# Attention residual tiles spread over more of the score run-ahead, and the rotary sum split by q and k so that q transposes start earlier

A Trainium2 kernel in raw Bass, reviewed for correctness before it was run.

## The reference

~~~python
import numpy as np
import jax
import jax.numpy as jnp
def _softmax(x, axis=-1):
    return jax.nn.softmax(x, axis=axis)
def _gelu(x):
    return jax.nn.gelu(x, approximate=True)
def _silu(x):
    return jax.nn.silu(x)
def _sigmoid(x):
    return jax.nn.sigmoid(x)
def _layernorm(x, axis=-1, eps=1e-05):
    m = jnp.mean(x, axis=axis, keepdims=True)
    v = jnp.var(x, axis=axis, keepdims=True)
    return (x - m) / jnp.sqrt(v + eps)
def _scatter_add(tgt, idx, src, axis=0):
    return tgt.at[idx].add(src)
def _segment_sum(src, seg, n):
    return jax.ops.segment_sum(src, seg, n)
kernel_name = 'mk_adaln_d1_jaxref_r4_333435'
def setup_inputs(seed: int=0):
    np.random.seed(seed)
    _w = jnp.asarray
    def _L0_attn_setup():
        import math
        import jax, jax.numpy as jnp
        import numpy as np
        PI = math.pi
        PHI = (1 + math.sqrt(5)) / 2
        B, T, D, H = (4, 256, 256, 16)
        DH = D // H
        def _chamber_beta_init(n_heads, layer_depth=0.5):
            lo = layer_depth * 0.5
            hi = 0.5 + layer_depth * 0.5
            frac = np.arange(n_heads) / max(n_heads - 1, 1)
            depth = lo + frac * (hi - lo)
            return (0.5 + 0.2 * (1.0 - 2.0 * depth)).astype(np.float32)
        key = jax.random.key(seed)
        ks = jax.random.split(key, 10)
        s = 0.02
        x = jax.random.normal(ks[0], (B, T, D), dtype=jnp.float32)
        Wa = jax.random.normal(ks[1], (D, H), jnp.float32) * s
        ba = jnp.zeros((H,), jnp.float32)
        We = jax.random.normal(ks[2], (D, H), jnp.float32) * s
        be = jnp.zeros((H,), jnp.float32)
        Wi = jax.random.normal(ks[3], (D, D), jnp.float32) * s
        Wo = jax.random.normal(ks[4], (D, D), jnp.float32) * s
        Wv = jax.random.normal(ks[5], (D, D), jnp.float32) * s
        Wout = jax.random.normal(ks[6], (D, D), jnp.float32) * s
        chi = jnp.ones((H,), jnp.float32)
        beta_p = jnp.asarray(_chamber_beta_init(H))
        iv_p = jnp.full((H,), 0.5, jnp.float32)
        ov_p = jnp.full((H,), 0.5, jnp.float32)
        return {'x': x, 'Wa': Wa, 'ba': ba, 'We': We, 'be': be, 'Wi': Wi, 'Wo': Wo, 'Wv': Wv, 'Wout': Wout, 'chi': chi, 'beta_p': beta_p, 'iv_p': iv_p, 'ov_p': ov_p}
    _L0_attn_in = _L0_attn_setup()
    def _L0_ffn_setup():
        import jax, jax.numpy as jnp
        import numpy as np
        DIM = 256
        DEPTH = 2
        HEADS = 8
        DIM_HEAD = 64
        WINDOW = 128
        INNER = HEADS * DIM_HEAD
        HID = int(DIM * 4 * 2 / 3)
        B, N = (2, 2048)
        QK_SCALE = 8.0
        def shift_token(t):
            t1, t2 = jnp.split(t, 2, axis=-1)
            t2 = jnp.pad(t2, ((0, 0), (1, 0), (0, 0)))[:, :-1]
            return jnp.concatenate([t1, t2], axis=-1)
        def l2norm(t):
            return t / jnp.clip(jnp.linalg.norm(t, axis=-1, keepdims=True), 1e-12)
        def rotate_half(x):
            x1, x2 = jnp.split(x, 2, axis=-1)
            return jnp.concatenate([-x2, x1], axis=-1)
        def rotary_xpos(q, k):
            n = q.shape[-2]
            half_idx = jnp.arange(0, DIM_HEAD, 2, dtype=jnp.float32)
            inv_freq = 1.0 / 10000.0 ** (half_idx / DIM_HEAD)
            t = jnp.arange(n, dtype=jnp.float32)
            freqs = t[:, None] * inv_freq[None, :]
            freqs = jnp.concatenate([freqs, freqs], axis=-1)
            base = (half_idx + 0.4 * DIM_HEAD) / (1.4 * DIM_HEAD)
            power = (t - n // 2) / float(WINDOW // 2)
            scale = base[None, :] ** power[:, None]
            scale = jnp.concatenate([scale, scale], axis=-1)
            cos, sin = (jnp.cos(freqs), jnp.sin(freqs))
            q = q * cos * scale + rotate_half(q) * sin * scale
            k = k * cos / scale + rotate_half(k) * sin / scale
            return (q, k)
        def local_attention(q, k, v):
            b, h, n, d = q.shape
            w = n // WINDOW
            bq = q.reshape(b, h, w, WINDOW, d) * QK_SCALE
            bk = k.reshape(b, h, w, WINDOW, d)
            bv = v.reshape(b, h, w, WINDOW, d)
            def look_around(t):
                p = jnp.pad(t, ((0, 0), (0, 0), (1, 0), (0, 0), (0, 0)))
                return jnp.concatenate([p[:, :, :w], p[:, :, 1:]], axis=3)
            bk, bv = (look_around(bk), look_around(bv))
            bt = jnp.arange(n).reshape(w, WINDOW)
            btp = jnp.pad(bt, ((1, 0), (0, 0)), constant_values=-1)
            btk = jnp.concatenate([btp[:w], btp[1:]], axis=1)
            sim = jnp.einsum('bhwid,bhwjd->bhwij', bq, bk)
            i = bt[:, :, None]
            j = btk[:, None, :]
            mask = (i < j) | (i > j + WINDOW) | (j == -1)
            sim = jnp.where(mask, -jnp.finfo(sim.dtype).max, sim)
            attn = jax.nn.softmax(sim, axis=-1)
            out = jnp.einsum('bhwij,bhwjd->bhwid', attn, bv)
            return out.reshape(b, h, n, d)
        def _layer(x, wqkv, qs, ksc, wo, lg, lb, w1, b1, w2, b2):
            b, n, _ = x.shape
            h = shift_token(x)
            qkv = h @ wqkv
            q, k, v = jnp.split(qkv, 3, axis=-1)
            to_heads = lambda t: t.reshape(b, n, HEADS, DIM_HEAD).transpose(0, 2, 1, 3)
            q, k, v = (to_heads(q), to_heads(k), to_heads(v))
            q = l2norm(q) * qs
            k = l2norm(k) * ksc
            q, k = rotary_xpos(q, k)
            o = local_attention(q, k, v)
            o = o.transpose(0, 2, 1, 3).reshape(b, n, INNER)
            x = x + o @ wo
            h = shift_token(x)
            mu = h.mean(-1, keepdims=True)
            var = h.var(-1, keepdims=True)
            h = (h - mu) / jnp.sqrt(var + 1e-05) * lg + lb
            h = h @ w1 + b1
            a, g = jnp.split(h, 2, axis=-1)
            h = a * jax.nn.gelu(g, approximate=False)
            x = x + h @ w2 + b2
            return x
        key = jax.random.key(seed)
        ks = jax.random.split(key, 6)
        return {'x': jax.random.normal(ks[0], (B, N, DIM), jnp.float32), 'wqkv': jax.random.normal(ks[1], (DEPTH, DIM, 3 * INNER), jnp.float32) * 0.02, 'q_scale': jnp.ones((DEPTH, DIM_HEAD), jnp.float32), 'k_scale': jnp.ones((DEPTH, DIM_HEAD), jnp.float32), 'wo': jax.random.normal(ks[2], (DEPTH, INNER, DIM), jnp.float32) * 0.02, 'ln_g': jnp.ones((DEPTH, DIM), jnp.float32), 'ln_b': jnp.zeros((DEPTH, DIM), jnp.float32), 'w1': jax.random.normal(ks[3], (DEPTH, DIM, 2 * HID), jnp.float32) * 0.02, 'b1': jnp.zeros((DEPTH, 2 * HID), jnp.float32), 'w2': jax.random.normal(ks[4], (DEPTH, HID, DIM), jnp.float32) * 0.02, 'b2': jnp.zeros((DEPTH, DIM), jnp.float32)}
    _L0_ffn_in = _L0_ffn_setup()
    _L0_c = _w((lambda *s: np.random.randn(*s).astype(np.float32) * 0.05)(8, 256))
    _L0_wmod = _w((lambda *s: np.random.randn(*s).astype(np.float32) * 0.05)(256, 6 * 256) * 256 ** (-0.5))
    _d = {'L0_attn_x': _L0_attn_in['x'], 'L0_attn_Wa': _L0_attn_in['Wa'], 'L0_attn_ba': _L0_attn_in['ba'], 'L0_attn_We': _L0_attn_in['We'], 'L0_attn_be': _L0_attn_in['be'], 'L0_attn_Wi': _L0_attn_in['Wi'], 'L0_attn_Wo': _L0_attn_in['Wo'], 'L0_attn_Wv': _L0_attn_in['Wv'], 'L0_attn_Wout': _L0_attn_in['Wout'], 'L0_attn_chi': _L0_attn_in['chi'], 'L0_attn_beta_p': _L0_attn_in['beta_p'], 'L0_attn_iv_p': _L0_attn_in['iv_p'], 'L0_attn_ov_p': _L0_attn_in['ov_p'], 'L0_ffn_wqkv': _L0_ffn_in['wqkv'], 'L0_ffn_q_scale': _L0_ffn_in['q_scale'], 'L0_ffn_k_scale': _L0_ffn_in['k_scale'], 'L0_ffn_wo': _L0_ffn_in['wo'], 'L0_ffn_ln_g': _L0_ffn_in['ln_g'], 'L0_ffn_ln_b': _L0_ffn_in['ln_b'], 'L0_ffn_w1': _L0_ffn_in['w1'], 'L0_ffn_b1': _L0_ffn_in['b1'], 'L0_ffn_w2': _L0_ffn_in['w2'], 'L0_ffn_b2': _L0_ffn_in['b2'], 'L0_c': _L0_c, 'L0_wmod': _L0_wmod}
    _x0 = _d['L0_attn_x']
    _d['L0_attn_x'] = jax.random.normal(jax.random.fold_in(jax.random.key(seed), 1), (8, 1024, 256), dtype=_x0.dtype)
    del _x0
    return _d
def reference(L0_attn_x, L0_attn_Wa, L0_attn_ba, L0_attn_We, L0_attn_be, L0_attn_Wi, L0_attn_Wo, L0_attn_Wv, L0_attn_Wout, L0_attn_chi, L0_attn_beta_p, L0_attn_iv_p, L0_attn_ov_p, L0_ffn_wqkv, L0_ffn_q_scale, L0_ffn_k_scale, L0_ffn_wo, L0_ffn_ln_g, L0_ffn_ln_b, L0_ffn_w1, L0_ffn_b1, L0_ffn_w2, L0_ffn_b2, L0_c, L0_wmod):
    def _L0_attn_ref(x, Wa, ba, We, be, Wi, Wo, Wv, Wout, chi, beta_p, iv_p, ov_p):
        import math
        import jax, jax.numpy as jnp
        import numpy as np
        PI = math.pi
        PHI = (1 + math.sqrt(5)) / 2
        B, T, D, H = (4, 256, 256, 16)
        DH = D // H
        def _chamber_beta_init(n_heads, layer_depth=0.5):
            lo = layer_depth * 0.5
            hi = 0.5 + layer_depth * 0.5
            frac = np.arange(n_heads) / max(n_heads - 1, 1)
            depth = lo + frac * (hi - lo)
            return (0.5 + 0.2 * (1.0 - 2.0 * depth)).astype(np.float32)
        Bb, Tt, Dd = x.shape
        Hh = Wa.shape[1]
        dh = Dd // Hh
        scale = math.sqrt(dh)
        aperture = jax.nn.sigmoid(x @ Wa + ba)
        expression = jax.nn.sigmoid(x @ We + be)
        inner = (x @ Wi).reshape(Bb, Tt, Hh, dh).transpose(0, 2, 1, 3)
        outer = (x @ Wo).reshape(Bb, Tt, Hh, dh).transpose(0, 2, 1, 3)
        alignment = jnp.einsum('bhqd,bhkd->bhqk', inner, outer) / scale
        attn_align = jax.nn.softmax(alignment, axis=-1)
        attn = attn_align * aperture.transpose(0, 2, 1)[..., :, None] * expression.transpose(0, 2, 1)[..., None, :]
        attn = attn / (attn.sum(axis=-1, keepdims=True) + 1e-08)
        v = (x @ Wv).reshape(Bb, Tt, Hh, dh).transpose(0, 2, 1, 3)
        converged = jnp.einsum('bhqk,bhkd->bhqd', attn, v)
        beta = jax.nn.sigmoid(beta_p)[None, :, None, None]
        iv = jax.nn.sigmoid(iv_p)[None, :, None, None]
        ov = jax.nn.sigmoid(ov_p)[None, :, None, None]
        angle = PI * beta
        ca, sa = (jnp.cos(angle), jnp.sin(angle))
        x_in = converged * iv
        half = dh // 2
        xr, xi = (x_in[..., :half], x_in[..., half:])
        chambered = jnp.concatenate([xr * ca - xi * sa, xr * sa + xi * ca], axis=-1) * ov
        rotated = chambered * jnp.tanh(chi)[None, :, None, None]
        combined = rotated.transpose(0, 2, 1, 3).reshape(Bb, Tt, Dd)
        return combined @ Wout
    def _L0_ffn_ref(x, wqkv, q_scale, k_scale, wo, ln_g, ln_b, w1, b1, w2, b2):
        import jax, jax.numpy as jnp
        import numpy as np
        DIM = 256
        DEPTH = 2
        HEADS = 8
        DIM_HEAD = 64
        WINDOW = 128
        INNER = HEADS * DIM_HEAD
        HID = int(DIM * 4 * 2 / 3)
        B, N = (2, 2048)
        QK_SCALE = 8.0
        def shift_token(t):
            t1, t2 = jnp.split(t, 2, axis=-1)
            t2 = jnp.pad(t2, ((0, 0), (1, 0), (0, 0)))[:, :-1]
            return jnp.concatenate([t1, t2], axis=-1)
        def l2norm(t):
            return t / jnp.clip(jnp.linalg.norm(t, axis=-1, keepdims=True), 1e-12)
        def rotate_half(x):
            x1, x2 = jnp.split(x, 2, axis=-1)
            return jnp.concatenate([-x2, x1], axis=-1)
        def rotary_xpos(q, k):
            n = q.shape[-2]
            half_idx = jnp.arange(0, DIM_HEAD, 2, dtype=jnp.float32)
            inv_freq = 1.0 / 10000.0 ** (half_idx / DIM_HEAD)
            t = jnp.arange(n, dtype=jnp.float32)
            freqs = t[:, None] * inv_freq[None, :]
            freqs = jnp.concatenate([freqs, freqs], axis=-1)
            base = (half_idx + 0.4 * DIM_HEAD) / (1.4 * DIM_HEAD)
            power = (t - n // 2) / float(WINDOW // 2)
            scale = base[None, :] ** power[:, None]
            scale = jnp.concatenate([scale, scale], axis=-1)
            cos, sin = (jnp.cos(freqs), jnp.sin(freqs))
            q = q * cos * scale + rotate_half(q) * sin * scale
            k = k * cos / scale + rotate_half(k) * sin / scale
            return (q, k)
        def local_attention(q, k, v):
            b, h, n, d = q.shape
            w = n // WINDOW
            bq = q.reshape(b, h, w, WINDOW, d) * QK_SCALE
            bk = k.reshape(b, h, w, WINDOW, d)
            bv = v.reshape(b, h, w, WINDOW, d)
            def look_around(t):
                p = jnp.pad(t, ((0, 0), (0, 0), (1, 0), (0, 0), (0, 0)))
                return jnp.concatenate([p[:, :, :w], p[:, :, 1:]], axis=3)
            bk, bv = (look_around(bk), look_around(bv))
            bt = jnp.arange(n).reshape(w, WINDOW)
            btp = jnp.pad(bt, ((1, 0), (0, 0)), constant_values=-1)
            btk = jnp.concatenate([btp[:w], btp[1:]], axis=1)
            sim = jnp.einsum('bhwid,bhwjd->bhwij', bq, bk)
            i = bt[:, :, None]
            j = btk[:, None, :]
            mask = (i < j) | (i > j + WINDOW) | (j == -1)
            sim = jnp.where(mask, -jnp.finfo(sim.dtype).max, sim)
            attn = jax.nn.softmax(sim, axis=-1)
            out = jnp.einsum('bhwij,bhwjd->bhwid', attn, bv)
            return out.reshape(b, h, n, d)
        def _layer(x, wqkv, qs, ksc, wo, lg, lb, w1, b1, w2, b2):
            b, n, _ = x.shape
            h = shift_token(x)
            qkv = h @ wqkv
            q, k, v = jnp.split(qkv, 3, axis=-1)
            to_heads = lambda t: t.reshape(b, n, HEADS, DIM_HEAD).transpose(0, 2, 1, 3)
            q, k, v = (to_heads(q), to_heads(k), to_heads(v))
            q = l2norm(q) * qs
            k = l2norm(k) * ksc
            q, k = rotary_xpos(q, k)
            o = local_attention(q, k, v)
            o = o.transpose(0, 2, 1, 3).reshape(b, n, INNER)
            x = x + o @ wo
            h = shift_token(x)
            mu = h.mean(-1, keepdims=True)
            var = h.var(-1, keepdims=True)
            h = (h - mu) / jnp.sqrt(var + 1e-05) * lg + lb
            h = h @ w1 + b1
            a, g = jnp.split(h, 2, axis=-1)
            h = a * jax.nn.gelu(g, approximate=False)
            x = x + h @ w2 + b2
            return x
        for l in range(DEPTH):
            x = _layer(x, wqkv[l], q_scale[l], k_scale[l], wo[l], ln_g[l], ln_b[l], w1[l], b1[l], w2[l], b2[l])
        return x
    x = L0_attn_x
    mod = (_silu(L0_c) @ L0_wmod).reshape(L0_c.shape[0], 6, 1, -1)
    sa, ca, ga, sb, cb, gb = (mod[:, 0], mod[:, 1], mod[:, 2], mod[:, 3], mod[:, 4], mod[:, 5])
    ga = (2 * (ga >= 0) - 1) * jnp.maximum(jnp.abs(ga), 0.25)
    gb = (2 * (gb >= 0) - 1) * jnp.maximum(jnp.abs(gb), 0.25)
    h = _layernorm(x, axis=-1) * (1 + ca) + sa
    x = x + ga * _L0_attn_ref(h, L0_attn_Wa, L0_attn_ba, L0_attn_We, L0_attn_be, L0_attn_Wi, L0_attn_Wo, L0_attn_Wv, L0_attn_Wout, L0_attn_chi, L0_attn_beta_p, L0_attn_iv_p, L0_attn_ov_p)
    h = _layernorm(x, axis=-1) * (1 + cb) + sb
    x = x + gb * _L0_ffn_ref(h, L0_ffn_wqkv, L0_ffn_q_scale, L0_ffn_k_scale, L0_ffn_wo, L0_ffn_ln_g, L0_ffn_ln_b, L0_ffn_w1, L0_ffn_b1, L0_ffn_w2, L0_ffn_b2)
    return x
_drawn_inputs = setup_inputs
def setup_inputs(seed=0):
    import zlib
    import numpy as np
    out = dict(_drawn_inputs(seed))
    spreads = {'L0_attn_ba': (0.0, 2.0),
     'L0_attn_be': (0.0, 0.8),
     'L0_attn_chi': (1.0, 0.6),
     'L0_attn_iv_p': (0.5, 0.6),
     'L0_attn_ov_p': (0.5, 0.6),
     'L0_ffn_q_scale': (1.0, 0.6),
     'L0_ffn_k_scale': (1.0, 0.6),
     'L0_ffn_ln_g': (1.0, 0.6),
     'L0_ffn_ln_b': (0.0, 0.8),
     'L0_ffn_b1': (0.0, 0.8),
     'L0_ffn_b2': (0.0, 0.449)}
    factors = {'L0_attn_Wa': 64.0,
     'L0_attn_We': 8.0,
     'L0_attn_Wi': 8.0,
     'L0_attn_Wo': 8.0,
     'L0_attn_Wv': 8.0,
     'L0_attn_Wout': 8.0,
     'L0_attn_beta_p': 8.0,
     'L0_ffn_wqkv': 6.941,
     'L0_ffn_wo': 6.823,
     'L0_ffn_w1': 4.768,
     'L0_ffn_w2': 4.748}
    for name, (base, spread) in spreads.items():
        noise = np.random.default_rng([zlib.crc32(name.encode()), seed]).standard_normal(out[name].shape)
        drawn = base * np.exp(spread * noise) if base else spread * noise
        out[name] = jnp.asarray(drawn.astype(out[name].dtype))
    for name, factor in factors.items():
        out[name] = (out[name] * factor).astype(out[name].dtype)
    return out
~~~

## The kernel before

This version passed the check below.

Parts that the change does not touch are left out, as marked.

~~~python
from contextlib import ExitStack
import numpy as np
import concourse.bass as bass
from concourse import mybir
F32 = mybir.dt.float32
BF16 = mybir.dt.bfloat16
ALU = mybir.AluOpType
ACT = mybir.ActivationFunctionType
AX = mybir.AxisListType
P = 128
B, T, D = 8, 1024, 256
NT = T // P
DC = D // P
HALF = 512
NH = T // HALF
H, DH = 16, 16
G = 4
NG = H // G
PART = 3
PAIRS_Q = (0, 0, 0, 1, 1, 2)
PAIRS_K = (0, 1, 2, 0, 1, 0)
KS = DH * len(PAIRS_Q)
NU = NG * NH
TU = G * NT // NH
MU = TU * NH
BLOCKS = 8
LN1_ALL = 2 + NT
AHEAD = MU + 12
NEXT = -(-(NU * MU - AHEAD) // 4)
CV_BANKS = (4, 5, 0, 1)
STATS = 4 * NT + 6
STACK_IN = 16 * 2 * len(PAIRS_Q)
VW = 32
NEA = 2 * H
PAIRS = B // 2
LAYERS, LH, LD = 2, 8, 64
INNER = LH * LD
HID = 682
FC = -(-HID // P)
FR = HID - (FC - 1) * P
LN_EPS = 1e-5
MASKED = -1e25
FREE = 1
SET_SILU, SET_ANGLE, SET_MOD, SET_ALL, ID_ALL = 3, 7, 23, 37, 7
def build(nc, x, Wa, ba, We, be, Wi, Wo, Wv, Wout, Wout_sw, head_vec, sgn, wqkv, q_scale, k_scale,
          wo, ln_g, ln_b, w1, b1, w2, b2, c, wmod, rope, mask, out):
    mod_d = nc.dram_tensor("mod_d", (B, 6 * D), F32, kind="Internal").ap()
    tab_d = nc.dram_tensor("tab_d", (NT, P, LAYERS * 4 * LD), F32, kind="Internal").ap()
    x1_d = nc.dram_tensor("x1_d", (B, T, D), F32, kind="Internal").ap()
    parts_d = nc.dram_tensor("parts_d", (2, PART, D, T), BF16, kind="Internal").ap()
    ctx = ExitStack()
    with ctx:
        def sem(name):
            return ctx.enter_context(nc.semaphore(name))
        def res(name, shape, dt=F32):
            return ctx.enter_context(nc.sbuf_tensor(name, shape, dt))
# ... lines 57 to 63 left out
        bias_ea = res("bias_ea", [P, NEA])
        wqkv_sb = res("wqkv_sb", [P, LAYERS, DC, 3 * INNER])
        wo_sb = res("wo_sb", [P, LAYERS, INNER // P, D])
        w1_sb = res("w1_sb", [P, LAYERS, DC, 2 * HID])
        w2_sb = res("w2_sb", [P, LAYERS, FC, D])
# ... lines 69 to 72 left out
        def nested(stack):
            return lambda name, shape, dt=F32: stack.enter_context(nc.sbuf_tensor(name, shape, dt))
# ... lines 75 to 114 left out
        with ExitStack() as scope:
# ... lines 116 to 121 left out
            S = [dict(
# ... lines 123 to 130 left out
                kT=tmp(f"kT_s{s}", [P, LAYERS, LH // 2, 2 * P]),
                v=tmp(f"v_s{s}", [P, LAYERS, 2, INNER]),
                oT=tmp(f"oT_s{s}", [P, INNER // P, P]),
                ush=tmp(f"ush_s{s}", [P, P]),
                crow=tmp(f"crow_s{s}", [1, LAYERS, P]),
# ... lines 136 to 149 left out
        psum = ctx.enter_context(nc.psum_tensor("psum", [P, 8, HALF], F32))
# ... lines 151 to 173 left out
        s_z = sem("s_z")
        s_z_exp = sem("s_z_exp")
        s_gate = sem("s_gate")
        s_stack_in = [sem(f"s_stack_in{k}") for k in range(2)]
        s_s_ps = sem("s_s_ps")
        s_max = sem("s_max")
        s_msplit = sem("s_msplit")
        s_mT_ps = sem("s_mT_ps")
        s_mrow = sem("s_mrow")
        s_m_in = [sem(f"s_m_in{k}") for k in range(2)]
        s_vg = sem("s_vg")
        s_st_ps = sem("s_st_ps")
        s_exp = sem("s_exp")
        s_pv = sem("s_pv")
        s_osb = sem("s_osb")
        s_oT_ps = sem("s_oT_ps")
        s_den = sem("s_den")
        s_conv = sem("s_conv")
        s_cvT_ps = sem("s_cvT_ps")
        s_cvT = [sem(f"s_cvT_{e}") for e in ("act", "dve")]
        s_att_ps = sem("s_att_ps")
        s_x1 = sem("s_x1")
        s_xr_in = sem("s_xr_in")
        s_x1_out = sem("s_x1_out")
        s_xs0_in = sem("s_xs0_in")
        s_xs_in = sem("s_xs_in")
        s_tab_in = sem("s_tab_in")
        s_zero = sem("s_zero")
        for s in range(2):
            S[s].update({"s_" + n: sem(f"s{s}_{n}") for n in (
                "mask_in ln0_ag ln0_rs ln0 uT_ps carry uT qkv sq vev ssum "
                "rn rope kn qkT_ps qz kT s_ps sm exp rz pn pT_ps pT o_ps oT kvprev "
                "wo_ps u1 sh_ps sh ub ln_ag ln_rs hl hl_ps hlT g_ps gelu act w2_ps u2 "
                "oo out").split()})
        X, Y = S
        def half(l, it, do, prev=True):
            before = (1 - l, it - 1 if l == 0 else it)
            for step in ("Xw2 Ys2 XuT Ys3 Xq01 Yp Xq2a Ywoa Ywob Xt Ysh Xq2b Xs0 Xs1 Xs2 Yh Xs3 Yw1a Yw1b "
                         "Xp | Yw2 Xwoa YuT Xwob Yq0a Xsh Yq0b Yq2a Xh Yq2b Xw1a Yt Xw1b Ys0 Ys1").split():
                if step == "|":
                    prev, before = True, (l, it)
                elif step[0] == "X":
                    do(step[1:], X, l, it)
                elif prev:
                    do(step[1:], Y, *before)
        def windows(eng, step):
            def pair(i, more):
                with eng.Fori(1, NT - 1) as t:
                    step(i, t, i * NT + t)
                step(i, NT - 1, i * NT + (NT - 1))
                if more:
                    step(i + 1, 0, i * NT + NT)
            with eng.Fori(0, PAIRS - 1) as i:
                pair(i, True)
            pair(PAIRS - 1, False)
        def is_window(t, n):
            return isinstance(t, int) and t == n
        def interleave(score, tile, rows):
            steps = [*range(DC), "add"]
            for t in range(5):
                tile(t, steps)
            later = [(t, step) for t in range(5, NT) for step in steps]
            for q in range(AHEAD):
                if q == MU + 4:
                    rows()
                score(q)
                if 5 <= q < 5 + 2 * len(later) and q % 2:
                    t, step = later[(q - 5) // 2]
                    tile(t, [step])
        block = ctx.enter_context(nc.Block())
        loads = [0, 0]
        @block.sync
        def _(sp):
            def load(dst, src):
                loads[0] += 1
                sp.dma_start(dst, src).then_inc(s_wts, 16)
            def load_f(dst, src):
                loads[1] += 1
                sp.dma_start(dst, src).then_inc(s_wf, 16)
            def x_load(dst, b):
                return sp.dma_start(dst[:].unsqueeze(1), x.rearrange("b (t p) d -> p b t d", p=P)[:, bass.ds(b, 1)])
            x_load(hn, 0).then_inc(s_x_in, 16)
            with nc.allow_non_contiguous_dma("small set-up vectors"):
                for k in range(DC):
                    load(cT[:, k, :], c.rearrange("b (k p) -> k p b", p=P)[k])
                load(wmod_sb[:], wmod.rearrange("(k p) n -> p k n", p=P))
                load(hv[:], head_vec)
                load(sgnc[:], sgn)
                load(wout_sb[:, 0], Wout.rearrange("(k p) n -> p k n", p=P))
                load(wout_sb[:, 1], Wout_sw.rearrange("(k p) n -> p k n", p=P))
                load(rope_sb[:], rope)
                for l in range(LAYERS):
                    for n, v in ((0, q_scale), (1, k_scale)):
                        load(scl[:, l, n, :], v[l].partition_broadcast(P))
                        load(scl[:, l, 2 + n, 0:LD // 2], v[l, LD // 2:LD].partition_broadcast(P))
                        load(scl[:, l, 2 + n, LD // 2:LD], v[l, 0:LD // 2].partition_broadcast(P))
                load(wi_sb[:, 0], Wi.rearrange("(k p) n -> p k n", p=P))
                load(wi_sb[:, 1], Wo.rearrange("(k p) n -> p k n", p=P))
                load(wvea[:, :, 0:D], Wv.rearrange("(k p) n -> p k n", p=P))
                load(wvea[:, :, D:D + H], We.rearrange("(k p) n -> p k n", p=P))
                load(wvea[:, :, D + H:D + NEA], Wa.rearrange("(k p) n -> p k n", p=P))
                load(bias_ea[:, 0:H], be.partition_broadcast(P))
                load(bias_ea[:, H:NEA], ba.partition_broadcast(P))
            md = mod_d.rearrange("b n -> (b n)")
            def modulation(b):
                sp.dma_start(modA[:].rearrange("p a d -> p (a d)"),
                             md[bass.ds(b * (6 * D), 3 * D)].partition_broadcast(P)).then_inc(s_mod_in, 16)
            sp.wait_ge(s_set_dve, SET_MOD)
            sp.nop(nofuse=True)
            sp.dma_start(mod_d, modsb[:]).then_inc(s_set_out, 16)
            sp.wait_ge(s_set_out, 16)
            sp.nop(nofuse=True)
            modulation(0)
            sp.wait_ge(s_set_dve, SET_ALL)
            sp.nop(nofuse=True)
            for l in range(LAYERS):
                sp.dma_start(tab_d.rearrange("t p (l n) -> l p t n", l=LAYERS)[l],
                             tabs[:, :, l].rearrange("p t a d -> p t (a d)")).then_inc(s_set_out, 16)
            sp.wait_ge(s_set_out, 16 * (1 + LAYERS))
            sp.nop(nofuse=True)
            def next_x(b):
# ... lines 295 to 390 left out
            def tables(t, it, wait):
                if wait:
                    for w in S:
                        sp.wait_ge(w["s_kn"], it * 2)
                        sp.nop(nofuse=True)
                sp.dma_start(tab[:].rearrange("p l a d -> p (l a d)"),
# ... lines 397 to 431 left out
        def _(pe):
# ... lines 433 to 520 left out
            def cv_group(b, c):
# ... lines 522 to 526 left out
                mm.then_inc(s_cvT_ps, 1)
            def out_tile(b, t, steps=range(DC)):
                if t == 0 and 0 in steps:
                    for e in range(2):
                        pe.wait_ge(s_cvT[e], b * 2 + 2)
                    pe.wait_ge(s_wga, b + 1)
                if t >= 2 and 0 in steps:
                    pe.wait_ge(s_x1, FREE + b * NT + t - 1)
                for k in (k for k in steps if k != "add"):
                    mm = pe.matmul(psum[:, 2 + t % 2, 0:D], cvT[:, k, t * P:(t + 1) * P], wga[:, k, :],
                                   start=(k == 0), stop=(k == DC - 1))
                    if k == DC - 1:
                        mm.then_inc(s_att_ps, 1)
            def start(b, last=None):
                interleave(lambda q: score_job(b, q), lambda t, steps: last is not None and out_tile(last, t, steps),
                           lambda: maxima(b, 0))
                if last is not None:
# ... lines 544 to 577 left out
                    v_done(b + 1)
                else:
                    pe.wait_ge(s_exp, b * (NU * 16) + NU * 16)
                for c in range(2, 4):
                    cv_group(b, c)
                if more:
                    start(b + 1, last=b)
                else:
                    for t in range(NT):
                        out_tile(b, t)
            for c in range(4):
                hT_group(0, c, False)
            for n in range(BLOCKS):
                for k in range(DC):
                    project(0, n, k)
            for t in range(NT):
                v_tile(0, t, False)
            v_done(0)
            start(0)
            with pe.Fori(0, B - 1) as b:
                batch(b, True)
            batch(B - 1, False)
            def w2_block(w, l, n):
                bk = w["bk"]
                hid = w["pT"][:].rearrange("p h k n -> p (h k) n")
                pe.wait_ge(w["s_act"], n * FC + FC)
                for cc in range(FC):
                    rows = P if cc < FC - 1 else FR
                    mm = pe.matmul(psum[:, bk, 0:D], hid[0:rows, cc, :], w2_sb[0:rows, l, cc, :],
                                   start=(cc == 0), stop=(cc == FC - 1))
                mm.then_inc(w["s_w2_ps"], 1)
            def blk(name, w, l, it, prev=True):
                n, bk = it * 2 + l, w["bk"]
                if name == "w2":
                    if prev:
                        w2_block(w, 1 - l, n - 1)
                elif name == "uT":
                    src = w["u0"] if l == 0 else w["u"]
                    if l == 0:
                        pe.wait_ge(w["s_ln0"], it * 3 + 3)
                    if l == 1 or prev:
                        pe.wait_ge(w["s_u2"], n)
                    for k in range(DC):
                        mm = pe.transpose(psum[:, bk, k * P:(k + 1) * P], src[:, k * P:(k + 1) * P], ident[:])
                    mm.then_inc(w["s_uT_ps"], 1)
                elif name in ("q01", "q0a", "q0b", "q2a", "q2b"):
                    if name in ("q01", "q0a"):
                        pe.wait_ge(w["s_uT"], n + 1)
                    steps = [(m, k) for m in range(3) for k in range(DC)]
                    steps = {"q01": steps[:2 * DC], "q0a": steps[:1], "q0b": steps[1:2 * DC],
                             "q2a": steps[2 * DC:-1], "q2b": steps[-1:]}[name]
                    for m, k in steps:
                        mm = pe.matmul(psum[:, bk + m, :], w["uT"][:, l, k * (P + 1):k * (P + 1) + P],
                                       wqkv_sb[:, l, k, m * INNER:(m + 1) * INNER],
                                       start=(k == 0), stop=(k == DC - 1))
                    if name not in ("q0a", "q2a"):
                        mm.then_inc(w["s_qkv"], 1)
                elif name == "t":
                    qk = w["big"][:].rearrange("p h n -> p (h n)")
                    pe.wait_ge(w["s_kn"], n + 1)
                    for m in range(2 * INNER // P):
                        mm = pe.transpose(psum[:, bk + m // 4, (m % 4) * P:(m % 4 + 1) * P],
                                          qk[:, m * P:(m + 1) * P], ident[:])
                        if m % 4 == 3:
                            mm.then_inc(w["s_qkT_ps"], 1)
                elif name in ("s0", "s1", "s2", "s3"):
                    if name == "s0":
                        pe.wait_ge(w["s_qz"], n + 1)
                        pe.wait_ge(w["s_kT"], n + 1)
                    if name == "s2":
                        pe.wait_ge(w["s_vev"], n + 1)
                    for h in (2 * int(name[1]), 2 * int(name[1]) + 1):
                        mm = pe.matmul(psum[:, bk + h // 2, (h % 2) * 2 * P:(h % 2 + 1) * 2 * P], w["qz"][:, h, :],
                                       w["kT"][:, l, h // 2, :], start=True, stop=True)
                    mm.then_inc(w["s_s_ps"], 1)
                elif name == "p":
                    for h in range(LH):
                        if h % 2 == 0:
                            pe.wait_ge(w["s_pn"], n * 4 + (h // 2 + 1))
                        for kb in range(2):
                            mm = pe.transpose(psum[:, bk + h // 2, (2 * (h % 2) + kb) * P:(2 * (h % 2) + kb + 1) * P],
                                              w["big"][:, h, kb * P:(kb + 1) * P], ident[:])
                        if h % 2:
                            mm.then_inc(w["s_pT_ps"], 1)
                    for m in range(LH // 2):
                        pe.wait_ge(w["s_pT"], n * 4 + (m + 1))
                        for kb in range(2):
                            for h in (2 * m, 2 * m + 1):
                                mm = pe.matmul(psum[(h % 2) * LD:(h % 2 + 1) * LD, bk, m * P:(m + 1) * P],
                                               w["v"][:, l, kb, h * LD:(h + 1) * LD], w["pT"][:, h, kb, :],
                                               start=(kb == 0), stop=(kb == 1))
                    mm.then_inc(w["s_o_ps"], 1)
                elif name in ("woa", "wob"):
                    if name == "woa":
                        pe.wait_ge(w["s_oT"], n + 1)
                    half_k = INNER // P // 2
                    for k in range(half_k) if name == "woa" else range(half_k, 2 * half_k):
                        mm = pe.matmul(psum[:, bk + 1, 0:D], w["oT"][:, k, :], wo_sb[:, l, k, :],
                                       start=(k == 0), stop=(k == INNER // P - 1))
                    if name == "wob":
                        mm.then_inc(w["s_wo_ps"], 1)
                elif name == "sh":
                    pe.wait_ge(w["s_u1"], n + 1)
                    pe.matmul(psum[:, bk + 2, 0:P], turned[:], w["u"][:, P:D], start=True, stop=True) \
                        .then_inc(w["s_sh_ps"], 1)
                elif name == "h":
                    pe.wait_ge(w["s_hl"], n * 2 + 2)
                    for k in range(DC):
                        mm = pe.transpose(psum[:, bk, k * P:(k + 1) * P], w["hl"][:, k * P:(k + 1) * P], ident[:])
                    mm.then_inc(w["s_hl_ps"], 1)
                elif name in ("w1a", "w1b"):
                    if name == "w1a":
                        pe.wait_ge(w["s_hlT"], n * 2 + 2)
                    for m in range(2 * FC - 2) if name == "w1a" else range(2 * FC - 2, 2 * FC):
                        cc, rows = m % FC, P if m % FC < FC - 1 else FR
                        col = (HID if m < FC else 0) + cc * P
                        for k in range(DC):
                            mm = pe.matmul(psum[0:rows, bk + 1 + m // 4, (m % 4) * P:(m % 4 + 1) * P],
                                           w1_sb[:, l, k, col:col + rows], w["hlT"][:, k, :],
                                           start=(k == 0), stop=(k == DC - 1))
                        if m % 4 == 3:
# ... lines 699 to 714 left out
        def _(act):
# ... lines 716 to 758 left out
            def blk(name, w, l, it):
                n, bk = it * 2 + l, w["bk"]
                if name == "A":
                    act.wait_ge(w["s_qkv"], n * 2 + 1)
                    act.activation(w["pT"][:].rearrange("p h k n -> p (h k n)")[:, 0:2 * INNER]
                                   .rearrange("p (a n) -> p a n", a=2), psum[:, bk:bk + 2, :], ACT.Square) \
                        .then_inc(w["s_sq"], 1)
# ... lines 766 to 834 left out
        def _(dve):
# ... lines 836 to 853 left out
            dve.wait_ge(s_set_act, 1)
            link(dve.tensor_scalar(ce[:], ce[:], 1.0, None, ALU.add))
            link(dve.reciprocal(ce[:], ce[:]))
            link(dve.tensor_tensor(cT[:], cT[:], ce[:], ALU.mult))
            assert chain[0] == SET_SILU
            dve.wait_ge(s_set_act, 3)
            link(dve.tensor_scalar(he[:, 0:3], he[:, 0:3], 1.0, None, ALU.add))
            link(dve.reciprocal(he[:, 0:3], he[:, 0:3]))
            link(dve.tensor_scalar(hc[:, 2], he[:, 0], float(np.pi), None, ALU.mult))
            link(dve.tensor_scalar(hc[:, 3], hc[:, 2], -1.0, float(np.pi / 2), ALU.mult, ALU.add))
            assert chain[0] == SET_ANGLE
            link(dve.tensor_tensor(hc[:, 0], he[:, 1], he[:, 2], ALU.mult))
# ... lines 866 to 869 left out
            for n in (1, 4):
                link(dve.tensor_scalar(modsb[:, n * D:(n + 1) * D], modsb[:, n * D:(n + 1) * D], 1.0, None, ALU.add))
            for k, n in enumerate((2, 5)):
                g = modsb[:, n * D:(n + 1) * D]
                link(dve.tensor_scalar(sg[:, k], g, 0.0, 2.0, ALU.is_ge, ALU.mult))
                link(dve.tensor_scalar(sg[:, k], sg[:, k], -1.0, None, ALU.add))
                link(dve.tensor_tensor(g, g, sg[:, k], ALU.mult))
                link(dve.tensor_scalar(g, g, 0.25, None, ALU.max))
# ... lines 878 to 882 left out
            for k in range(DC):
                link(dve.tensor_scalar(wout_sb[:, 0, k], wout_sb[:, 0, k], hc[:, 5, k:k + 1], None, ALU.mult))
                link(dve.scalar_tensor_tensor(out=wfold[:, k], in0=wout_sb[:, 1, k], scalar=hc[:, 4, k:k + 1],
                                              in1=wout_sb[:, 0, k], op0=ALU.mult, op1=ALU.add))
            for l in range(LAYERS):
                for a in range(4):
# ... lines 889 to 906 left out
            def logits(b, prev):
# ... lines 908 to 910 left out
                for t in range(NT):
                    dve.wait_ge(s_v_ps, b * NT + t + 1)
                    dve.wait_ge(s_v, b * NT + t + 1)
                    dve.tensor_tensor(zt[:, t, :], psum[:, t % 4, D:D + NEA], bias_ea[:], ALU.add).then_inc(s_z, 1)
            def gates(b):
                dve.wait_ge(s_z_exp, b + 1)
                dve.tensor_scalar(zt[:], zt[:], 1.0, None, ALU.add).then_inc(s_gate, 1)
                dve.wait_ge(s_gate, b * 3 + 1)
                dve.reciprocal(zt[:, :, 0:H], zt[:, :, 0:H]).then_inc(s_gate, 1)
# ... lines 920 to 942 left out
            def normalise(b, u):
# ... lines 944 to 950 left out
                dve.wait_ge(s_den, c0 + (u * 3 + 1))
                dve.tensor_tensor(den[:], ov[:, :, :, DH], den[:], ALU.add).then_inc(s_den, 1)
                dve.wait_ge(s_den, c0 + (u * 3 + 2))
                dve.reciprocal(den[:], den[:]).then_inc(s_den, 1)
# ... lines 955 to 958 left out
            def residual(b, t):
                if t == 0:
                    dve.wait_ge(s_xr_in, b * 16 + 16)
                dve.wait_ge(s_att_ps, b * NT + t + 1)
                dve.tensor_tensor(xr[:, t, :], psum[:, 2 + t % 2, 0:D], xr[:, t, :], ALU.add).then_inc(s_x1, 1)
            def start(b, last=None):
                def take(q):
                    maximum(b, q)
                    if q == MU - 1:
                        split(b, 0)
                interleave(take, lambda t, steps: last is not None and "add" in steps and residual(last, t),
                           lambda: rows(b, 0))
            def batch(b, more):
# ... lines 972 to 1010 left out
            dve.wait_ge(s_hn, 1)
            dve.tensor_tensor(hn[:], hn[:], modA[:, 0].unsqueeze(1).broadcast_to([P, NT, D]), ALU.add).then_inc(s_hn, 1)
            for c in range(4):
                take_hT(0, c)
# ... lines 1015 to 1018 left out
            gates(0)
            start(0)
            with dve.Fori(0, B - 1) as b:
                batch(b, True)
            batch(B - 1, False)
            def ln0(w, s, t, it):
                x1 = xs[:, s, bass.ds(t, 1), :].rearrange("p o d -> p (o d)")
                dve.bn_stats(w["x1n"][:], x1).then_inc(w["s_ln0_ag"], 1)
                dve.wait_ge(w["s_ln0_ag"], it * 2 + 1)
                dve.nop(nofuse=True)
                dve.bn_aggr(w["mv0"][:], w["x1n"][:]).then_inc(w["s_ln0_ag"], 1)
            def ln0_end(w, s, t, it):
                x1 = xs[:, s, bass.ds(t, 1), :].rearrange("p o d -> p (o d)")
                dve.wait_ge(w["s_ln0_rs"], it * 2 + 2)
                dve.tensor_scalar(w["u0"][:], x1, w["mv0"][:, 0:1], w["rs0"][:], ALU.subtract, ALU.mult).then_inc(w["s_ln0"], 1)
                dve.wait_ge(w["s_ln0"], it * 3 + 1)
                dve.tensor_tensor(w["u0"][:], w["u0"][:], modF[:, s, 1], ALU.mult).then_inc(w["s_ln0"], 1)
                dve.wait_ge(w["s_ln0"], it * 3 + 2)
                dve.tensor_tensor(w["u0"][:], w["u0"][:], modF[:, s, 0], ALU.add).then_inc(w["s_ln0"], 1)
            def finish_layer(w, l, n):
                dve.wait_ge(w["s_w2_ps"], n + 1)
                dve.wait_ge(w["s_ub"], n + 1)
                dve.tensor_tensor(w["u"][:], psum[:, w["bk"], 0:D], w["u"][:], ALU.add).then_inc(w["s_u2"], 1)
            def finish(w, s, t, it):
                x1 = xs[:, s, bass.ds(t, 1), :].rearrange("p o d -> p (o d)")
                dve.wait_ge(w["s_u2"], it * 2 + 2)
                dve.wait_ge(w["s_out"], FREE + it * 16)
                dve.tensor_tensor(w["o"][:], w["u"][:], gateF[:, s], ALU.mult).then_inc(w["s_oo"], 1)
                dve.wait_ge(w["s_oo"], it * 2 + 1)
                dve.tensor_tensor(w["o"][:], w["o"][:], x1, ALU.add).then_inc(w["s_oo"], 1)
            def blk(name, w, l, t, it, prev=True):
                n, bk = it * 2 + l, w["bk"]
                flat = w["big"][:].rearrange("p h n -> p (h n)")
                if name == "F":
                    if prev:
                        finish_layer(w, 1 - l, n - 1)
                elif name == "U":
                    uT = w["uT"][:, l]
                    dve.wait_ge(w["s_uT_ps"], n + 1)
                    dve.tensor_copy(uT[:, P + 1:P + 2], zero[:, 0:1] if is_window(t, 0) else uT[:, 2 * P + 1:2 * P + 2]) \
                        .then_inc(w["s_carry"], 1)
                    dve.wait_ge(w["s_carry"], n + 1)
                    dve.tensor_copy(uT[:, 0:2 * (P + 2)].rearrange("p (a n) -> p a n", a=2)[:, :, 0:P],
                                    psum[:, bk, 0:D].rearrange("p (a n) -> p a n", a=2)).then_inc(w["s_uT"], 1)
                elif name == "A2":
                    sq = w["pT"][:].rearrange("p h k n -> p (h k n)")[:, 0:2 * INNER].rearrange("p (h d) -> p h d", d=LD)
                    qk = psum[:, bk:bk + 2, :].rearrange("p a (h d) -> p a h d", d=LD)
                    rot = flat[:, 0:2 * INNER].rearrange("p (a h d) -> p a h d", a=2, d=LD)
                    rs = flat[:, 2 * INNER:4 * INNER].rearrange("p (a h d) -> p a h d", a=2, d=LD)
                    dve.wait_ge(s_tab_in, it * 16 + 16)
                    dve.wait_ge(w["s_sq"], n + 1)
                    dve.tensor_reduce(w["ss"][:], sq, AX.X, ALU.add).then_inc(w["s_ssum"], 1)
                    dve.tensor_tensor(rot, qk, tab[:, l, 0:2].unsqueeze(2).broadcast_to([P, 2, LH, LD]), ALU.mult) \
                        .then_inc(w["s_rope"], 1)
                    hd = LD // 2
                    for lo, hi in ((0, hd), (hd, 0)):
                        ins = dve.tensor_tensor(rs[:, :, :, lo:lo + hd], qk[:, :, :, hi:hi + hd],
                                                tab[:, l, 2:4, lo:lo + hd].unsqueeze(2).broadcast_to([P, 2, LH, hd]), ALU.mult)
                    ins.then_inc(w["s_rope"], 1)
                    dve.wait_ge(w["s_rope"], n * 3 + 2)
                    dve.tensor_tensor(flat[:, 0:2 * INNER], flat[:, 0:2 * INNER], flat[:, 2 * INNER:4 * INNER], ALU.add) \
                        .then_inc(w["s_rope"], 1)
                    dve.wait_ge(w["s_rope"], n * 3 + 3)
                    dve.wait_ge(w["s_rn"], n * 4 + 2)
                    dve.tensor_tensor(rot[:, 1], rot[:, 1], w["rn"][:, LH:2 * LH].unsqueeze(2).broadcast_to([P, LH, LD]), ALU.mult) \
                        .then_inc(w["s_kn"], 1)
                elif name == "B1":
                    dve.wait_ge(w["s_qkT_ps"], n * 2 + 2)
                    dve.wait_ge(w["s_kvprev"], FREE + it * 4)
                    dve.tensor_copy(w["kT"][:, l, :, P:2 * P], psum[:, bk + 1, :].rearrange("p (m q) -> p m q", q=P)) \
                        .then_inc(w["s_kT"], 1)
                elif name in ("B2", "B2a", "B2b", "B2c"):
                    if name == "B2":
                        dve.wait_ge(w["s_mask_in"], it * 16 + 16)
                        dve.wait_ge(w["s_rn"], n * 4 + 4)
                    for h in {"B2": range(0, 2), "B2a": range(2, 4), "B2b": range(4, 6), "B2c": range(6, 8)}[name]:
                        if h % 2 == 0:
                            dve.wait_ge(w["s_s_ps"], n * (LH // 2) + h // 2 + 1)
                            dve.nop(nofuse=True)
                        ins = dve.tensor_tensor_reduce(out=w["big"][:, h, :],
                                                       in0=psum[:, bk + h // 2, (h % 2) * 2 * P:(h % 2 + 1) * 2 * P],
                                                       in1=w["mask"][:], scale=w["rn"][:, h:h + 1], scalar=-3.4e38,
                                                       op0=ALU.add, op1=ALU.max, accum_out=w["mx"][:, h:h + 1])
                    if name in ("B2a", "B2c"):
                        a = 0 if name == "B2a" else 4
                        ins.then_inc(w["s_sm"], 1)
                        dve.wait_ge(w["s_sm"], n * 4 + (a // 2 + 1))
                        dve.tensor_scalar(w["mx"][:, a:a + 4], w["mx"][:, a:a + 4], -1.0, None, ALU.mult).then_inc(w["s_sm"], 1)
                elif name == "B3":
                    for m in range(4):
                        dve.wait_ge(w["s_exp"], n * 4 + m + 1)
                        dve.reciprocal(w["rz"][:, 2 * m:2 * m + 2], w["z"][:, 2 * m:2 * m + 2]).then_inc(w["s_rz"], 1)
                        dve.wait_ge(w["s_rz"], n * 4 + m + 1)
                        for h in (2 * m, 2 * m + 1):
                            ins = dve.tensor_scalar(w["big"][:, h, :], w["big"][:, h, :], w["rz"][:, h:h + 1], None, ALU.mult)
                        ins.then_inc(w["s_pn"], 1)
                elif name == "C1":
                    dve.wait_ge(w["s_wo_ps"], n + 1)
                    dve.tensor_tensor(w["u"][:], psum[:, bk + 1, 0:D], (w["u0"] if l == 0 else w["u"])[:], ALU.add) \
                        .then_inc(w["s_u1"], 1)
                elif name == "C2":
                    dve.wait_ge(w["s_u1"], n + 1)
                    dve.bn_stats(w["st"][:, 0, :], w["u"][:, 0:P]).then_inc(w["s_ln_ag"], 1)
                    dve.wait_ge(w["s_sh_ps"], n + 1)
                    dve.tensor_copy(w["ush"][:], psum[:, bk + 2, 0:P]).then_inc(w["s_sh"], 1)
                    dve.wait_ge(w["s_sh"], n * 3 + 1)
                    dve.tensor_copy(w["ush"][0:1, :], w["crow"][:, l]).then_inc(w["s_sh"], 1)
                    dve.wait_ge(w["s_sh"], n * 3 + 2)
                    dve.tensor_copy(w["crow"][:, l], zero[0:1, :] if is_window(t, NT - 1) else psum[0:1, bk + 2, 0:P]) \
                        .then_inc(w["s_sh"], 1)
                    dve.bn_stats(w["st"][:, 1, :], w["ush"][:]).then_inc(w["s_ln_ag"], 1)
                    dve.wait_ge(w["s_ln_ag"], n * 3 + 2)
                    dve.nop(nofuse=True)
                    dve.bn_aggr(w["mv"][:], w["st"][:].rearrange("p a n -> p (a n)")).then_inc(w["s_ln_ag"], 1)
                elif name == "C3":
                    dve.wait_ge(w["s_ln_rs"], n * 2 + 2)
                    for k, src in ((0, w["u"][:, 0:P]), (1, w["ush"][:])):
                        dve.tensor_scalar(w["hl"][:, k * P:(k + 1) * P], src, w["mv"][:, 0:1], w["rs"][:], ALU.subtract, ALU.mult) \
                            .then_inc(w["s_hl"], 1)
                elif name == "D1":
                    dve.wait_ge(w["s_hl_ps"], n + 1)
                    for k in range(DC):
                        dve.tensor_scalar(w["hlT"][:, k, :], psum[:, bk, k * P:(k + 1) * P], lnv[:, l, 0, k:k + 1],
                                          lnv[:, l, 1, k:k + 1], ALU.mult, ALU.add).then_inc(w["s_hlT"], 1)
                elif name == "D2":
                    dve.wait_ge(w["s_hl"], n * 2 + 2)
                    dve.tensor_tensor(w["u"][:], w["u"][:], b2_sb[:, l], ALU.add).then_inc(w["s_ub"], 1)
                    gl = w["pT"][:].rearrange("p h k n -> p (h k) n")
                    dve.wait_ge(w["s_gelu"], n * FC + FC)
                    dve.wait_ge(w["s_g_ps"], n * 3 + 3)
                    for cc in range(FC):
                        rows, m = (P if cc < FC - 1 else FR), FC + cc
                        dve.scalar_tensor_tensor(out=gl[0:rows, cc, :],
                                                 in0=psum[0:rows, bk + 1 + m // 4, (m % 4) * P:(m % 4 + 1) * P],
                                                 scalar=b1_sb[0:rows, l, 0, cc:cc + 1], in1=gl[0:rows, cc, :],
                                                 op0=ALU.add, op1=ALU.mult).then_inc(w["s_act"], 1)
            def turn(l, t, it, prev=True, ahead=True):
                t_before = NT - 1 if is_window(t, 0) else t - 1
# ... lines 1157 to 1230 left out
        def _(gp):
# ... lines 1232 to 1250 left out
            def norm(b):
                c0 = b * LN1_ALL
                gp.wait_ge(s_stats1, b * (2 * NT) + 2 * NT)
                gp.nop(nofuse=True)
                gp.tensor_scalar(rs1[:], mv1[:, :, 1], LN_EPS, 1.0, ALU.add, ALU.mult).then_inc(s_ln1, 1)
                gp.wait_ge(s_ln1, c0 + 1)
                gp.nop(nofuse=True)
# ... lines 1258 to 1277 left out
            def modulate(b):
# ... lines 1279 to 1283 left out
                gp.nop(nofuse=True)
                gp.tensor_tensor(hn[:], hn[:], modA[:, 0].unsqueeze(1).broadcast_to([P, NT, D]), ALU.add).then_inc(s_hn, 1)
            def values(b, g):
                if g == 0:
# ... lines 1288 to 1311 left out
            def ln0(w, it):
                gp.wait_ge(w["s_ln0_ag"], it * 2 + 2)
                gp.nop(nofuse=True)
                gp.tensor_scalar(w["rs0"][:], w["mv0"][:, 1:2], LN_EPS, 1.0, ALU.add, ALU.mult).then_inc(w["s_ln0_rs"], 1)
                gp.wait_ge(w["s_ln0_rs"], it * 2 + 1)
                gp.nop(nofuse=True)
                gp.tensor_tensor(w["rs0"][:], w["rs0"][:], neghalf[:, 0:1], ALU.pow).then_inc(w["s_ln0_rs"], 1)
            def blk(name, w, l, t, it):
# ... lines 1320 to 1340 left out
                elif name == "D":
                    gp.wait_ge(w["s_ln_ag"], n * 3 + 3)
                    gp.nop(nofuse=True)
                    gp.tensor_scalar(w["rs"][:], w["mv"][:, 1:2], LN_EPS, 1.0, ALU.add, ALU.mult).then_inc(w["s_ln_rs"], 1)
                    gp.wait_ge(w["s_ln_rs"], n * 2 + 1)
                    gp.nop(nofuse=True)
# ... lines 1347 to 1394 left out
def kernel(**inputs):
# ... lines 1396 to 1414 left out
    aps = {k: nc.dram_tensor("in_" + k, v.shape, mybir.dt.from_np(v.dtype), kind="ExternalInput").ap()
           for k, v in arrays.items()}
    aps["out"] = nc.dram_tensor("out_x", (B, T, D), F32, kind="ExternalOutput").ap()
# ... lines 1418 to 1421 left out
~~~

## The change

At the start of a batch, only two output-projection tiles of the previous batch now run before the score run-ahead. The other six are threaded through it, so the two PSUM banks they alternate between no longer hold up the first scores. In the local-attention half, the rotary add is split into a q add and a k add with separate semaphore steps. TensorE can then transpose q while VectorE still adds and normalises k.

~~~diff
--- before.py
+++ after.py
@@ -229,11 +229,11 @@
         def is_window(t, n):
             return isinstance(t, int) and t == n
         def interleave(score, tile, rows):
             steps = [*range(DC), "add"]
-            for t in range(5):
+            for t in range(2):
                 tile(t, steps)
-            later = [(t, step) for t in range(5, NT) for step in steps]
+            later = [(t, step) for t in range(2, NT) for step in steps]
             for q in range(AHEAD):
                 if q == MU + 4:
                     rows()
                 score(q)
@@ -633,10 +633,13 @@
                     if name not in ("q0a", "q2a"):
                         mm.then_inc(w["s_qkv"], 1)
                 elif name == "t":
                     qk = w["big"][:].rearrange("p h n -> p (h n)")
-                    pe.wait_ge(w["s_kn"], n + 1)
                     for m in range(2 * INNER // P):
+                        if m == 0:
+                            pe.wait_ge(w["s_rope"], n * 4 + 3)
+                        elif m == 4:
+                            pe.wait_ge(w["s_kn"], n + 1)
                         mm = pe.transpose(psum[:, bk + m // 4, (m % 4) * P:(m % 4 + 1) * P],
                                           qk[:, m * P:(m + 1) * P], ident[:])
                         if m % 4 == 3:
                             mm.then_inc(w["s_qkT_ps"], 1)
@@ -1074,12 +1077,13 @@
                     for lo, hi in ((0, hd), (hd, 0)):
                         ins = dve.tensor_tensor(rs[:, :, :, lo:lo + hd], qk[:, :, :, hi:hi + hd],
                                                 tab[:, l, 2:4, lo:lo + hd].unsqueeze(2).broadcast_to([P, 2, LH, hd]), ALU.mult)
                     ins.then_inc(w["s_rope"], 1)
-                    dve.wait_ge(w["s_rope"], n * 3 + 2)
-                    dve.tensor_tensor(flat[:, 0:2 * INNER], flat[:, 0:2 * INNER], flat[:, 2 * INNER:4 * INNER], ALU.add) \
-                        .then_inc(w["s_rope"], 1)
-                    dve.wait_ge(w["s_rope"], n * 3 + 3)
+                    dve.wait_ge(w["s_rope"], n * 4 + 2)
+                    for a in range(2):
+                        dve.tensor_tensor(flat[:, a * INNER:(a + 1) * INNER], flat[:, a * INNER:(a + 1) * INNER],
+                                          flat[:, (2 + a) * INNER:(3 + a) * INNER], ALU.add).then_inc(w["s_rope"], 1)
+                    dve.wait_ge(w["s_rope"], n * 4 + 4)
                     dve.wait_ge(w["s_rn"], n * 4 + 2)
                     dve.tensor_tensor(rot[:, 1], rot[:, 1], w["rn"][:, LH:2 * LH].unsqueeze(2).broadcast_to([P, LH, LD]), ALU.mult) \
                         .then_inc(w["s_kn"], 1)
                 elif name == "B1":
~~~

## The check

The check is the build for the chip, then a run in the instruction-level simulator with its race detector on. The run must end, and the outputs must be finite and agree with the reference within bounds. The ways it can end:

A. it passes
B. a data race: two accesses to the same memory (SBUF, PSUM or DRAM) that nothing orders, a PSUM bank conflict among them
C. a semaphore race: a wait that different increments can meet, or an increment or clear that is not ordered with a wait and can change what the wait sees
D. deadlock or hang: instructions wait on each other for ever, whether the build finds the cycle, the simulator stops, or the run times out
E. NaN or inf turns up in an output or on the way
F. wrong values: finite, but they differ from the reference by more than the check allows
G. a read of memory that was never written or still holds another tile's data, or an access out of bounds
H. the build refuses the kernel: no space, an operand or instruction that the hardware rules do not allow, or a check of the builder such as low-precision accumulation
I. the chip stops the program with an error

## The review, before the run

**Trip counts in `interleave`.** `TU = 4*8//2 = 16`, `MU = 32` and `AHEAD = 44`. `later` now has 6*3 = 18 steps. They run at odd q from 5 to 39, since the bound is 5 + 36 = 41, so all fit below 44 and the index `(q - 5) // 2` covers 0..17. PE and DVE walk the same list.

**Banks 2 and 3, `s_att_ps`, `s_x1`.** PE writes bank `2 + t % 2` and DVE's `residual` reads it. Reuse is held by `pe.wait_ge(s_x1, FREE + b * NT + t - 1)`, which needs residual t-2. For t = 2, residual 0 is in DVE's opening pair. For t = 4, PE waits at q = 17 and DVE does residual 2 after maximum 9. For t = 7, PE waits at q = 35 and residual 5 follows maximum 27. Each awaited residual precedes that point in DVE's order, so no cycle forms. The wait sits under `0 in steps`, so it fires once per tile, and step "add" issues no matmul.

**New overlap with `rows()`.** This place deserves the least trust. At q = 36 PE runs `maxima(b, 0)` between tile 7's k = 0 matmul (q = 35) and its k = 1 matmul (q = 37). Tile 7's accumulation in bank 3 is open then. Before, the tiles ended at q = 21.
- If `maxima` wrote bank 3, its start flag would clear the has_written bits that tile 7 needs (the Trainium skill, "PSUM — Partial Sum Buffer").
- Its bank is not shown. The same helper appears to serve every unit. `s_exp` counts 16 per unit against 32 score-transpose blocks, which suggests two-bank exps rotating over banks 0..3. That makes bank 3 an unlikely home for it.

**After the run-ahead.** Residual 7 now comes after maximum 39 instead of 21. The next user of banks 2 and 3 must wait for it. PE's `start` has an `if last is not None:` straight after `interleave`, the natural place for a full `s_x1` wait. Scores up to q = 39 stay inside the first two units, so they should need only the first stack. An SP wait on `s_x1` before the x1 store should therefore not block them.

**`s_rope` counts.** Each n now gives four increments: the cosine product, the second half of the swapped product, add a = 0, add a = 1. The waits are `n * 4 + 2` before the adds, `n * 4 + 3` on PE and `n * 4 + 4` before the k scaling. All shown uses are converted, and n = it*2 + l steps by one per layer visit. All increments come from VectorE in order. PE already relies on intermediate counts of that kind in `s_x1`.

**q region of `big`.** Transposes m = 0..3 read columns 0..511, exactly what add a = 0 writes. DVE then writes only columns 512..1023, through add a = 1 and `rot[:, 1]`. Transposes m = 4..7 still wait for `s_kn`. B2 overwrites `big` only after scores that depend on these transposes.

**Bank `bk`.** The q transposes overwrite the q projection.
- DVE's readers are the cosine and swapped products. Both finish before the adds, by `n * 4 + 2` and VectorE order.
- ACT's Square also reads the bank. DVE waits `s_sq` before any of this, so PE inherits that order.
- The remaining DVE work is in SBUF, so no collision arises there. Bank `bk + 1` keeps its old guard.

**Earlier `s_qkT_ps`.** The first increment can arrive sooner. The `qz` evacuation it should release follows PE's previous score matmuls in PE order.

**Deadlock in `t`.** The new wait is met earlier in A2 than `s_kn`, so it is strictly weaker.

**Shapes and numerics.** `flat[:, (2 + a) * INNER:(3 + a) * INNER]` matches the a-th block of `rs`. The arithmetic is the same, and no new memory is read.

Chances: A 0.83, B 0.06, C 0.02, D 0.03, E 0.01, F 0.03, G 0.01, H 0.01, I 0.00.

Forecast: A

## The result

The version passed the check.

## Which parts matter

Each of these was run through the same check:

- the change without its part at lines 233 to 235 (from `for t in range(5):`) of the kernel before: passed the check
- the change without its part at lines 637 to 639 (from `pe.wait_ge(w["s_kn"], n + 1)`) of the kernel before: passed the check
- the change without its part at lines 1078 to 1081 (from `dve.wait_ge(w["s_rope"], n * 3 + 2)`) of the kernel before: deadlocked ("DeadlockException: Deadlock detected! / simulate(): machine quiescent with 31 timeline(s) still parked — deadlock: /   core 0 I-12761: parked on SemWait { wait: SyncWait { sync_type: semaphore, id: 169, ant_name: Some("s0_qkT_ps"), wait_mode: sem_ge_imm, wait_value: Some(4), wait_reg: None }, receive_overhead_ns: 11 }")

## Why

**The count of `s_rope`.** This is the one place where a run with a part left out decides.
- VectorE's A2 now raises `s_rope` four times per n: the cosine product, the second half of the swapped product, and one for each of the two adds. Its own waits are `n * 4 + 2` and `n * 4 + 4`, and TensorE waits on `n * 4 + 3`.
- With the VectorE part left out, A2 raises it three times per n while TensorE still waits on `n * 4 + 3`. At n = 0 both numbers are 3 and the wait is met. At n = 1 the total is 6 and the wait asks for 7.
- Code order explains the deadlock. On VectorE, A2 of n = 1 brings the count to 6. A later A2 must bring the seventh. B1 waits on `s_qkT_ps` for `n * 2 + 2`, which is 4 at n = 1. On TensorE, the wait in "t" stands before the first transpose, and both `s_qkT_ps` increments of n = 1 come after it.
- So TensorE waits for a seventh increment, while the consumers of that step wait for TensorE's transposes. The tool shows a waiter on `s0_qkT_ps` with `wait_value: Some(4)`, which fits the B1 wait. The message does not name the engine, and the VectorE order around A2 and B1 is partly left out.

**One direction only.** Leaving out the TensorE part passed. With the old wait on `s_kn` ahead of all eight transposes, the four-step count is merely finer than needed. TensorE's new wait needs the new count, but the new count does not need the new wait.

**The q half of `big`.** Transposes m = 0..3 read columns 0..511. The add a = 0 writes exactly those, and its increment is the third. In the rest of A2 VectorE writes only columns 512..1023 of `big`, and transposes m = 4..7 keep `pe.wait_ge(w["s_kn"], n + 1)`. A wait on `n * 4 + 2`, or a dropped wait at m = 4, would leave a read unordered with a write (not run).

**Bank `bk`.** The q transposes overwrite the q projection early. VectorE's two products that read it are covered by `dve.wait_ge(w["s_rope"], n * 4 + 2)`. ScalarE's Square is covered by `dve.wait_ge(w["s_sq"], n + 1)`, which stands earlier on VectorE. Everything VectorE does in A2 after the wait on `n * 4 + 2` is in SBUF.

**The k scaling.** It reads what the add a = 1 wrote on the same engine. `dve.wait_ge(w["s_rope"], n * 4 + 4)` orders the two. A wait one lower would not cover the k add (not run).

**The run-ahead.** The 18 later steps fall on odd q from 5 to 39, below `AHEAD` = 44. From t = 2 on, each tile waits for the residual two tiles back before it writes its bank. Tile 4 starts at q = 17 and residual 2 comes at q = 9. Tile 7 starts at q = 35 and residual 5 comes at q = 27. The version passed with this part and without it.

**Not settled.** Tile 7 is open in bank 3 when `maxima(b, 0)` runs at q = 36, and the bank that `maxima` writes is in left-out lines. The pass says that nothing went wrong there, not which line ensures it. No run shows whether either part makes the kernel faster.

## On a chip

The pass gives no time on hardware, so the earlier q transposes and the thinner opening are unproven as gains. The Trainium skill ("PSUM — Partial Sum Buffer") says two engines on one bank and quadrant at once raise an error on the chip. The orderings found in the code keep the shown accesses to bank `bk` and banks 2 and 3 apart, but accesses in left-out lines, to these banks or others, rest on the simulator's race detector alone.

## The review in hindsight

The forecast was right. The step that decided it was the count: "Each n now gives four increments", followed by matching all three waits to it. The run without the VectorE part confirms that this numbering carries the change: with either of the other two parts left out alone the check still passes, and without this one it deadlocks.

The tile arithmetic also holds when worked again: tile 4 starts at q = 17 after residual 2 at q = 9, and tile 7 at q = 35 after residual 5 at q = 27.

The review gave "the least trust" to tile 7 being open while `maxima(b, 0)` runs, and closed it with an inference from `s_exp` counts. It marked that inference as such, and the lines that would settle it are left out. It called all shown `s_rope` uses converted, which was right. It did not need to work out that a wait with stride 4 against three increments would be met at n = 0 and stop at n = 1.

## What to carry to other kernels

When a step is split so that it raises a semaphore once more per trip, renumber every wait on it in every engine, and work the numbers for the second trip. Here a stride of 4 against 3 increments agreed at n = 0 and deadlocked at n = 1. When a consumer is let in earlier, list the columns and the bank it touches, and find the wait that orders it with each other reader and writer of them, before and after, including readers on a third engine.
